# A change to a kernel

A Trainium2 kernel in Tile for eight cores. Each change is traced through the code before it is run; then its result is given, and at the end why.

## The inputs

From the reference program:

~~~python
kernel_name = 'mk_adj_resnorm_d4_adj_512_b93380'
~~~

The reference program's inputs, by name, type and shape, before any split over the cores:

~~~text
x: bfloat16 [2708, 512]
adj: bfloat16 [2708, 2708]
L0_gnn_W: bfloat16 [512, 512]
L0_gnn_b: bfloat16 [512]
L1_gnn_W_Q: bfloat16 [512, 512]
L1_gnn_W_K: bfloat16 [512, 512]
L1_gnn_W_V: bfloat16 [512, 512]
L2_gnn_Wq: bfloat16 [512, 512]
L2_gnn_bq: bfloat16 [512]
L2_gnn_Wk: bfloat16 [512, 512]
L2_gnn_bk: bfloat16 [512]
L2_gnn_Wv: bfloat16 [512, 512]
L2_gnn_bv: bfloat16 [512]
L3_gnn_W: bfloat16 [512, 512]
L3_gnn_b: bfloat16 [512]
~~~

## The kernel

This version passes the check below. Parts that the changes do not touch are left out, as marked.

~~~python
import math
from concourse import mybir
import concourse.bass as bass
from concourse.libnrt import PhysicalAddress
from concourse.masks import make_identity
from concourse.replica_groups import get_dma_mask_from_physical, logical_to_physical_core_id
F32 = mybir.dt.float32
BF = mybir.dt.bfloat16
HF = mybir.dt.float16
ALU = mybir.AluOpType
ACTF = mybir.ActivationFunctionType
AX = mybir.AxisListType
N = 2708
D = 512
R = 8
L = 339
W = (128, 128, 83)
O = (0, 128, 256)
T = 3
W2 = W[2]
W2L = N - (R - 1) * L - O[2]
REM = N - 2 * R * 128
KU = (R, R, -(-REM // 128))
KT = sum(KU)
KBASE = (0, R, 2 * R)
KL = REM - (KU[2] - 1) * 128
PAD = KT * 128 - N
CB = (0, R * 128, 2 * R * 128)
CW = (R * 128, R * 128, REM)
SL = D // R
ISQ = 1.0 / math.sqrt(D)
GROUPS = [list(range(8))]
MESH = ("core_a", "core_b", "hbm")
def input_shard_spec():
    return {
        "L0_gnn_W": (MESH, None),
        "L1_gnn_W_K": (MESH, None),
        "L2_gnn_Wk": (None, MESH),
        "L2_gnn_Wv": (MESH, None),
    }
def kernel(tc, ins, outs):
# ... lines 42 to 44 left out
    with (
# ... lines 46 to 48 left out
        tc.tile_pool(name="dram", bufs=1, space=bass.MemoryType.DRAM) as dram,
# ... lines 50 to 53 left out
    ):
        nc.scalar.preload_act_table_set("natural_log_exp_and_others")
        def load_w(key, name, tag, eng=nc.sync):
            pool, bufs = (big, 3) if tag == "PT" else (cst, 1)
            w = pool.tile([128, 4, D], BF, name=name, tag=tag, bufs=bufs)
            eng.dma_start(out=w[:], in_=ins[key].rearrange("(c p) d -> p c d", p=128))
            return w
        def load_s(eng, key, name):
            w = cst.tile([SL, D], BF, name=name)
            eng.dma_start(out=w[:], in_=ins[key][:, :])
            return w
        wks = load_s(nc.scalar, "L1_gnn_W_K", "wks")
        wq = load_w("L1_gnn_W_Q", "wq", "r0", nc.scalar)
        A = big.tile([128, T, N], BF, name="A")
# ... lines 68 to 74 left out
        X = [big.tile([128, KU[u], D], BF, name=f"X{u}", tag=f"V{u}") for u in range(T)]
        xr = x[0:R * L - L, :].rearrange("(r l) d -> l r d", l=L)
        def load_x(u, h):
            r0, r1 = (0, 4) if h == 0 else (4, 7)
            nc.sync.dma_start(out=X[u][:, r0:r1, :], in_=xr[O[u]:O[u] + 128, r0:r1, :])
            if h == 1:
                b = 7 * L + O[u]
                nc.sync.dma_start(out=X[u][:, 7, :], in_=x[b:b + 128, :])
        load_x(0, 0)
        nc.vector.memset(X[2][:, KU[2] - 1, :], 0.0)
        xl = big.tile([128, T, D], BF, name="xl")
        bb = cst.tile([128, 3, D], BF, name="bb")
        def behind(ap):
            gate = dram.tile([1, 1], F32, name="gate")
            nc.sync.dma_start(out=gate[:], in_=ap)
        def load_x2():
            for r in range(R):
                src, n, dst = r * L + O[2], (W2L if r == R - 1 else W2), r * W2
                while n:
                    k, p = divmod(dst, 128)
                    m = min(n, 128 - p)
                    nc.sync.dma_start(out=X[2][p:p + m, k, :], in_=x[src:src + m, :])
                    src, dst, n = src + m, dst + m, n - m
        def load_rest():
            nc.sync.dma_start(out=xl[:, 0:2, :], in_=x[bass.ds(row0, 256), :].rearrange("(t p) d -> p t d", p=128))
            nc.sync.dma_start(out=xl[0:W2L, 2, :], in_=x[bass.ds(row0 + O[2], W2L), :])
            nc.sync.dma_start(out=xl[W2L:W2, 2, :], in_=x[bass.ds(row4, W2 - W2L), :])
            for i, key in enumerate(("L0_gnn_b", "L2_gnn_bv", "L3_gnn_b")):
                nc.sync.dma_start(out=bb[:, i, :], in_=ins[key].rearrange("(o d) -> o d", o=1).to_broadcast([128, D]))
        idb = cst.tile([128, 128], BF, name="idb")
        make_identity(nc, idb[:])
        idh = cst.tile([128, 128], HF, name="idh")
        nc.gpsimd.tensor_copy(idh[:], idb[:])
        idf = cst.tile([128, 128], F32, name="idf")
        nc.gpsimd.tensor_copy(idf[:], idb[:])
        ones = cst.tile([1, 128], BF, name="ones")
        nc.vector.memset(ones[:], 1.0)
        onesf = cst.tile([1, 128], F32, name="onesf")
        nc.vector.memset(onesf[:], 1.0)
        eps = cst.tile([128, 2], F32, name="eps")
        nc.vector.memset(eps[:, 0:1], 1e-5)
        nc.vector.memset(eps[:, 1:2], 1e-8)
        w0t = cst.tile([128, 4, SL], BF, name="w0t")
        pack1 = cst.tile([128, 2 * SL + 1], F32, name="pack1")
        pack = cst.tile([128, 8, SL], BF, name="pack")
        dg = cst.tile([128, T, 2], F32, name="dg")
        nc.vector.memset(dg[:], 1.0)
        def spread(dst, src, pattern):
            with tc.collective(replica_groups=GROUPS, shared_outs=[dst], sems=1) as cc:
                inc = cc.remote_dma_broadcast_einops(dst, src, remote_sem=cc.sems[0], repeat=pattern)
                cc.wait_inc(cc.sems[0], inc, acquire=[dst])
        dve, act = nc.vector.tensor_copy, nc.scalar.copy
        Ar = big.tile([128, T, REM + PAD], BF, name="Ar")
        nc.vector.memset(Ar[:, :, REM:REM + PAD], 0.0)
        AT = big.tile([128, KT, L], BF, name="AT")
        SPLIT = 1000
        def degree(t):
            w = W[t]
            junk = wk.tile([128, N + PAD], BF, name="junk", tag="Pt")
            n = SPLIT if t == 2 else N
            nc.vector.tensor_scalar(out=junk[0:w, 0:n], in0=A[0:w, t, 0:n], scalar1=1.0, scalar2=0.0, op0=ALU.mult,
                                    op1=ALU.add, accum_out=dg[0:w, t, 0:1])
            if n < N:
                nc.scalar.activation(junk[0:w, n:N], A[0:w, t, n:N], ACTF.Copy, accum_out=dg[0:w, t, 1:2])
        def inv_sqrt_degree(t):
            if t == 2:
                nc.vector.tensor_tensor(out=dg[:, t, 0:1], in0=dg[:, t, 0:1], in1=dg[:, t, 1:2], op=ALU.add)
            nc.scalar.activation(lnd[:, t:t + 1], dg[:, t, 0:1], ACTF.Ln, bias=eps[:, 1:2])
            nc.scalar.activation(dis[:, t:t + 1], lnd[:, t:t + 1], ACTF.Exp, scale=-0.5)
        def pack_rest(t):
            w = W[t]
            nc.gpsimd.tensor_copy(Ar[0:w, t, 0:7 * W2].rearrange("p (r f) -> p r f", r=7),
                                  A[0:w, t, 0:7 * L].rearrange("p (r l) -> p r l", r=7)[:, :, O[2]:L])
            nc.gpsimd.tensor_copy(Ar[0:w, t, 7 * W2:REM], A[0:w, t, 7 * L + O[2]:N])
        def transpose_a(t, u, cp, pool=tpp):
            w = W[t]
            ps = pool.tile([128, R, 128], BF, name="tpA", tag={tpp: "tp", sp: "s", accp: "acc"}[pool])
            for j in range(KU[u]):
                src = A[0:w, t, j * L + O[u]:j * L + O[u] + 128] if u < 2 else Ar[0:w, t, j * 128:j * 128 + 128]
                nc.tensor.transpose(ps[:, j, 0:w], src, idb[0:w, 0:w])
            cp(AT[:, KBASE[u]:KBASE[u] + KU[u], O[t]:O[t] + w], ps[:, 0:KU[u], 0:w])
        def transpose_s(src, dst):
            ps = accp.tile([128, 4, SL], BF, name="tpS", tag="acc")
            for c in range(4):
                nc.tensor.transpose(ps[:, c, :], src[:, c * 128:(c + 1) * 128], idb[0:SL, 0:SL])
            nc.scalar.copy(dst, ps[:])
        wqt = big.tile([128, 4, D], BF, name="wqt", tag="PT", bufs=3)
        qs = cst.tile([128, 4], F32, name="qs")
        def transpose_q(c):
            ps = accp.tile([128, D], BF, name="tpW", tag="acc")
            for r in range(4):
                nc.tensor.transpose(ps[:, r * 128:(r + 1) * 128], wq[:, r, c * 128:(c + 1) * 128], idb[:])
            nc.scalar.activation(wqt[:, c, :], ps[:], ACTF.Copy, accum_out=qs[:, c:c + 1])
        dis = cst.tile([128, T], F32, name="dis")
        lnd = cst.tile([128, T], F32, name="lnd")
        disg = [cst.tile([128, R, 1], F32, name=f"disg{u}") for u in range(2)]
        disd = dram.tile([R, W2], F32, name="disd")
        disr = cst.tile([128, KU[2]], F32, name="disr")
        w0g = cst.tile([128, R, 4, SL], BF, name="w0g", tag="G2")
        wkt = cst.tile([128, 4, SL], BF, name="wkt")
        qb = wk.tile([128, 4, 128], BF, name="qb", tag="vl")
        g = {}
        def g1_mean():
            nc.gpsimd.tensor_scalar(out=qs[:], in0=qs[:], scalar1=-1.0 / D, scalar2=None, op0=ALU.mult)
            for c in range(4):
                nc.gpsimd.tensor_scalar(out=qb[:, c, :], in0=idb[:], scalar1=0.0, scalar2=qs[:, c:c + 1],
                                        op0=ALU.mult, op1=ALU.add)
        def g1_product():
            g["p"] = accp.tile([128, 4, SL], F32, name="gps", tag="acc")
            for m in range(4):
                for c in range(4):
                    nc.tensor.matmul(g["p"][:, m, :], lhsT=wqt[:, c, m * 128:(m + 1) * 128], rhs=wkt[:, c, :],
                                     start=(c == 0), stop=False)
                for c in range(4):
                    nc.tensor.matmul(g["p"][:, m, :], lhsT=qb[:, c, :], rhs=wkt[:, c, :], start=False, stop=(c == 3))
        def scale_x(k0, k1):
            for k in range(k0, k1):
                u = 0 if k < R else 1 if k < 2 * R else 2
                j, m = k - KBASE[u], KL if k == KT - 1 else 128
                s = disg[u][0:m, j, :] if u < 2 else disr[0:m, j:j + 1]
                nc.vector.tensor_scalar(out=X[u][0:m, j, :], in0=X[u][0:m, j, :], scalar1=s, scalar2=None,
                                        op0=ALU.mult)
        def xk(k, c):
            u = 0 if k < R else 1 if k < 2 * R else 2
            return X[u][:, k - KBASE[u], c * 128:(c + 1) * 128]
        with tc.collective(replica_groups=GROUPS, shared_outs=[disg[0][:], disg[1][:], disd[:]], sems=3) as cc:
            def send_dis(t):
                if t < 2:
                    return cc.remote_dma_broadcast_einops(disg[t][:], dis[:, t:t + 1], remote_sem=cc.sems[t],
                                                          repeat="R p f -> S p R f")
                return cc.remote_dma_broadcast_einops(disd[:], dis[0:W2, 2:3], remote_sem=cc.sems[2],
                                                      repeat="R p f -> S R (p f)")
# ... lines 207 to 242 left out
        def load_dis():
            nc.sync.dma_start(out=disr[:, 0:KU[2] - 1],
                                in_=dflat[0:(KU[2] - 1) * 128].rearrange("(k p) -> p k", p=128))
            nc.sync.dma_start(out=disr[0:KL, KU[2] - 1:KU[2]],
                                in_=dflat[(KU[2] - 1) * 128:REM].rearrange("(p k) -> p k", k=1))
        gm = cst.tile([128, 2], F32, name="gm")
        gx = cst.tile([1, 1], F32, name="gx")
        pack1g = cst.tile([128, R, 2 * SL + 1], F32, name="pack1g")
        def g1_absmax():
            nc.vector.tensor_reduce(out=gm[:, 0:1], in_=g["p"][:], op=ALU.max, axis=AX.XY, apply_absolute_value=True)
        def g1_max():
            g["m"] = accp.tile([128, 128], F32, name="mps", tag="acc")
            nc.tensor.matmul(g["m"][0:1, :], lhsT=gm[:, 0:1], rhs=idf[:], start=True, stop=True)
            nc.vector.tensor_reduce(out=gx[:], in_=g["m"][0:1, :], op=ALU.max, axis=AX.X)
            nc.vector.tensor_scalar(out=gx[:], in0=gx[:], scalar1=1e-30, scalar2=None, op0=ALU.max)
# ... lines 258 to 272 left out
        hps = [sp.tile([128, 256], F32, name="hps", tag="s") for c in range(4)]
        def hidden(k0, k1):
            for k in range(k0, k1):
                for c in range(4):
                    nc.tensor.matmul(hps[c][:], lhsT=xk(k, c), rhs=AT[:, k, 0:256],
                                     start=(k == 0), stop=(k == KT - 1))
# ... lines 279 to 287 left out
        wk2s = cst.tile([128, 4, SL], BF, name="wk2s")
        nc.sync.dma_start(out=wk2s[:], in_=ins["L2_gnn_Wk"].rearrange("(c p) s -> p c s", p=128))
        bq4 = cst.tile([4, 128], BF, name="bq4")
# ... lines 291 to 301 left out
        for t in range(T):
            r = wk.tile([128, D], F32, name="res")
            nc.vector.tensor_tensor(out=r[0:W[t], :], in0=xl[0:W[t], t, :], in1=bb[0:W[t], 0, :], op=ALU.add)
            res.append(r)
        h0 = big.tile([128, 4, L], BF, name="h0")
        for c in range(4):
            (dve, act)[c % 2](h0[:, c, 0:256], hps[c][:])
        G1 = cst.tile([128, 4, R, SL], HF, name="G1")
        smax = cst.tile([128, 2], F32, name="smax")
        ratio = cst.tile([128, R], F32, name="ratio")
        srs = pack1g[:, :, 2 * SL:2 * SL + 1]
        nc.vector.tensor_reduce(out=smax[:, 0:1], in_=srs, op=ALU.max, axis=AX.XY)
        sc1 = cst.tile([128, 1], F32, name="sc1")
        nsc1 = cst.tile([128, 1], F32, name="nsc1")
# ... lines 316 to 326 left out
        def layernorm(xp, t, odt, name, ebias=None, st=None):
            w = W[t]
            mv = wk.tile([128, 2], F32, name="mv")
            rs = wk.tile([128, 2], F32, name="rs")
            if st is None:
                st = wk.tile([128, 1, 6], F32, name="st")
                nc.vector.bn_stats(out=st[0:w, 0, :], in_=xp[0:w, :])
            nc.vector.bn_aggr(out=mv[0:w, :], in_=st[0:w, :, :].rearrange("p a b -> p (a b)"))
            nc.scalar.activation(rs[0:w, 0:1], mv[0:w, 1:2], ACTF.Ln,
                                 bias=eps[0:w, 0:1] if ebias is None else ebias)
            nc.scalar.activation(rs[0:w, 1:2], rs[0:w, 0:1], ACTF.Exp, scale=-0.5)
            def end():
                xn = wk.tile([128, D], odt, name=name, tag="x", bufs=6)
                nc.vector.tensor_scalar(out=xn[0:w, :], in0=xp[0:w, :], scalar1=mv[0:w, 0:1], scalar2=rs[0:w, 1:2],
                                        op0=ALU.subtract, op1=ALU.mult)
                return xn
            return end
        xs = {1: {}, 2: {}, 3: {}}
        hts = {1: {}, 2: {}, 3: {}}
        def transpose_x(layer, t):
            w = W[t]
            wp = w + w % 2
            ps = tpp.tile([128, 4, wp], HF, name="tpX", tag="tp")
            for c in range(4):
                nc.tensor.transpose(ps[:, c, 0:w], xs[layer][t][0:w, c * 128:(c + 1) * 128], idh[0:w, 0:w])
            ht = wk.tile([128, 4, w], HF, name="ht", tag=f"ht{t}", bufs=2)
            nc.scalar.copy(ht[:], ps[:, :, 0:w])
            hts[layer][t] = ht
        def project(ht, t, w):
            ps = sp.tile([128, D], F32, name="pj", tag="s")
            for c in range(4):
                nc.tensor.matmul(ps[0:W[t], :], lhsT=ht[:, c, :], rhs=w(c), start=(c == 0), stop=(c == 3))
            return ps
        Hs, Vs, tts, vls = {}, {}, {}, {}
        def send_h(layer, u):
            H = big.tile([128, R, 4, W[u]], HF, name=f"H{layer}{u}", tag=f"H{u}")
            Hs[layer, u] = H
            spread(H[:], hts[layer][u][:], "R p c f -> S p R c f")
        def send_v(layer, u):
            if layer not in Vs:
                Vs[layer] = [big.tile([128, KU[i], D], BF, name=f"V{layer}{i}", tag=f"{'H' if layer == 3 else 'V'}{i}")
                             for i in range(T)]
            V, vl = Vs[layer], vls[layer, u]
            if u < 2:
                spread(V[u][:], vl[:], "R p f -> S p R f")
                return
            nc.vector.memset(V[2][:, KU[2] - 1, :], 0.0)
            vd = dram.tile([R * W2, D], BF, name="vd")
            spread(vd[:], vl[0:W2, :], "R p f -> S (R p) f")
            n = (KU[2] - 1) * 128
            nc.sync.dma_start(out=V[2][:, 0:KU[2] - 1, :], in_=vd[0:n, :].rearrange("(k p) d -> p k d", p=128))
            nc.sync.dma_start(out=V[2][0:KL, KU[2] - 1, :], in_=vd[n:REM, :])
        G2 = cst.tile([128, 4, R, SL], BF, name="G2")
        crl = cst.tile([1, SL], F32, name="crl")
        crow = cst.tile([128, 4], F32, name="crow")
        crd = dram.tile([R, SL], F32, name="crd")
        packg = cst.tile([128, R, 8, SL], BF, name="packg")
        def left(layer, t):
            w, ht = W[t], hts[layer][t]
            ps = accp.tile([128, 4, w], F32, name="tt", tag="acc")
            for c in range(4):
                for k in range(4):
                    gk = (G1 if layer == 1 else G2)[:, k, 2 * c:2 * c + 2, :]
                    nc.tensor.matmul(ps[:, c, :], lhsT=gk, rhs=ht[:, k, :], start=(k == 0), stop=(k == 3))
            tt = wk.tile([128, 4, w], HF if layer == 1 else BF, name="tt", tag=f"tt{t}", bufs=1)
            if layer == 1:
                act(tt[:], ps[:])
            else:
                nc.vector.scalar_tensor_tensor(out=tt[:], in0=ps[:], scalar=ISQ / 2,
                                               in1=crow[:].unsqueeze(2).to_broadcast([128, 4, w]),
                                               op0=ALU.mult, op1=ALU.add)
            tts[layer, t] = tt
        def values(layer, t):
            w = W[t]
            ps = project(hts[layer][t], t, (lambda c: wv[:, c, :]) if layer == 1 else (lambda c: packg[:, :, c, :]))
            vl = wk.tile([128, D], BF, name="vl")
            if layer == 1:
                nc.scalar.copy(vl[0:w, :], ps[0:w, :])
            else:
                nc.vector.tensor_tensor(out=vl[0:w, :], in0=ps[0:w, :], in1=bb[0:w, 1, :], op=ALU.add)
            vls[layer, t] = vl
        def end0(t):
            w = W[t]
            ps = sp.tile([128, D], F32, name="y0", tag="s")
            for c in range(4):
                nc.tensor.matmul(ps[0:w, :], lhsT=h0[:, c, O[t]:O[t] + w], rhs=w0g[:, :, c, :],
                                 start=(c == 0), stop=(c == 3))
            xp = wk.tile([128, D], F32, name="xp", bufs=2)
            nc.vector.scalar_tensor_tensor(out=xp[0:w, :], in0=ps[0:w, :], scalar=dis[0:w, t:t + 1],
                                           in1=res[t][0:w, :], op0=ALU.mult, op1=ALU.add)
            return xp
        hp2 = accp.tile([128, 4, W2], F32, name="hp2", tag="acc")
        def hidden2(c):
            for k in range(KT):
                nc.tensor.matmul(hp2[:, c, :], lhsT=xk(k, c), rhs=AT[:, k, O[2]:L],
                                 start=(k == 0), stop=(k == KT - 1))
# ... lines 423 to 430 left out
        send_h(1, 0)
        xs[1][1] = layernorm(xp1, 1, HF, "x1")()
        hidden2(3)
        act(h0[:, :, O[2]:L], hp2[:])
        left(1, 0)
        transpose_x(1, 1)
        send_h(1, 1)
        xp2 = end0(2)
        cnt = cst.tile([128, T], F32, name="cnt")
        deg1 = cst.tile([128, T], F32, name="deg1")
        dege = cst.tile([128, T], F32, name="dege")
        cnt2 = cst.tile([128, T, 2], F32, name="cnt2")
        nc.vector.memset(cnt2[:], 1.0)
        db = big.tile([128, T, D], BF, name="db", tag="xl")
        crs = {}
        def count(t):
            w = W[t]
            for h in range(2):
                junk = big.tile([128, N // 2], BF, name="S", bufs=3)
                nc.vector.tensor_scalar(out=junk[0:w, :], in0=A[0:w, t, h * N // 2:(h + 1) * N // 2], scalar1=0.0,
                                        scalar2=0.0, op0=ALU.not_equal, op1=ALU.add, accum_out=cnt2[0:w, t, h:h + 1])
        def count_end():
            nc.vector.tensor_tensor(out=cnt[:], in0=cnt2[:, :, 0], in1=cnt2[:, :, 1], op=ALU.add)
            nc.vector.tensor_scalar(out=cnt[:], in0=cnt[:], scalar1=1.0, scalar2=None, op0=ALU.max)
            nc.vector.tensor_scalar(out=deg1[:], in0=cnt[:], scalar1=1.0, scalar2=None, op0=ALU.add)
            nc.vector.tensor_tensor(out=dege[:], in0=cnt[:], in1=cnt[:], op=ALU.mult)
            nc.vector.tensor_scalar(out=dege[:], in0=dege[:], scalar1=1e-5, scalar2=None, op0=ALU.mult)
            for t in range(T):
                nc.vector.tensor_scalar(out=db[:, t, :], in0=bb[:, 2, :], scalar1=cnt[:, t:t + 1], scalar2=None,
                                        op0=ALU.mult)
        class Attention:
            def __init__(self, layer, groups):
                self.layer, self.groups = layer, groups
                self.Pt = [wk.tile([128, N + PAD], BF, name="Pt") for t in range(T)]
                for p in self.Pt:
                    nc.vector.memset(p[:, N:N + PAD], 0.0)
                self.mx = [wk.tile([128, 6], F32, name="mx") for t in range(T)]
                self.nm = [wk.tile([128, T], F32, name="nm") for t in range(T)]
                self.sm = [wk.tile([128, T], F32, name="sm") for t in range(T)]
                self.fs = [wk.tile([128, T], F32, name="f") for t in range(T)]
                self.rss = [wk.tile([128, 5], F32, name="ss") for t in range(T)]
                self.PT = {}
            def scores(self, i, t):
                layer, w, u = self.layer, W[t], self.groups[i]
                H, Pt, mx, nm, sm, fs = Hs[layer, u], self.Pt[t], self.mx[t], self.nm[t], self.sm[t], self.fs[t]
                S = big.tile([128, R * 128], F32, name="S", bufs=3)
                for g in range(2):
                    ps = sp.tile([128, 4, W[u]], F32, name="sps", tag="s")
                    for c in range(4):
                        nc.tensor.matmul(ps[0:w, :, :], lhsT=tts[layer, t][:, c, :], rhs=H[:, 4 * g:4 * g + 4, c, :],
                                         start=(c == 0), stop=(c == 3))
                    if u < 2:
                        src = ps[0:w, :, :]
                        if g == 0:
                            av = A[0:w, t, 0:4 * L].rearrange("p (r l) -> p r l", r=4)[:, :, O[u]:O[u] + 128]
                        else:
                            av = A[0:w, t, O[u] + 4 * L - 211:O[u] + 4 * L - 211 + 4 * L].rearrange(
                                "p (r l) -> p r l", r=4)[:, :, 211:L]
                        sv = S[0:w, g * 512:g * 512 + 512].rearrange("p (r f) -> p r f", r=4)
                    else:
                        c0 = g * 4 * W2
                        c1 = min(c0 + 4 * W2, REM)
                        src = ps[0:w, :, :].rearrange("p r f -> p (r f)")[:, 0:c1 - c0]
                        av = Ar[0:w, t, c0:c1]
                        sv = S[0:w, c0:c1]
                    nc.vector.tensor_tensor_reduce(
                        out=sv, in0=src, in1=av, scale=1.0 if layer == 1 else 2.0, scalar=-3.0e38,
                        op0=ALU.mult if layer == 1 else ALU.add, op1=ALU.max,
                        accum_out=mx[0:w, 2 * i + g:2 * i + g + 1])
                nu = nm[0:w, i:i + 1]
                neg = wk.tile([128, 6], F32, name="neg")
                nc.vector.tensor_scalar(out=neg[0:w, 0:2 * i + 2], in0=mx[0:w, 0:2 * i + 2],
                                        scalar1=nsc1[0:w, :] if layer == 1 else -1.0, scalar2=3.0e38, op0=ALU.mult,
                                        op1=ALU.min, accum_out=nu)
                if i == T - 1:
                    nc.scalar.activation(fs[0:w, :], nm[0:w, :], ACTF.Exp, bias=nu, scale=-1.0)
                nc.scalar.activation(Pt[0:w, CB[u]:CB[u] + CW[u]], S[0:w, 0:CW[u]], ACTF.Exp, bias=nu,
                                     scale=sc1[0:w, :] if layer == 1 else 1.0, accum_out=sm[0:w, i:i + 1])
            def total(self, t):
                w, ss = W[t], self.rss[t]
                nc.vector.tensor_tensor_reduce(out=ss[0:w, 0:T], in0=self.sm[t][0:w, :], in1=self.fs[t][0:w, :],
                                               scale=1.0, scalar=0.0, op0=ALU.mult, op1=ALU.add,
                                               accum_out=ss[0:w, 3:4])
                nc.vector.reciprocal(ss[0:w, 4:5], ss[0:w, 3:4])
                nc.vector.tensor_scalar(out=ss[0:w, 0:T], in0=self.fs[t][0:w, :], scalar1=ss[0:w, 4:5], scalar2=None,
                                        op0=ALU.mult)
            def transpose_p(self, t, i, cp):
                w, u = W[t], self.groups[i]
                if i == 0:
                    self.PT[t] = big.tile([128, KT, w], BF, name="PT", bufs=3)
                PT = self.PT[t]
                ps = tpp.tile([128, R, w + w % 2], BF, name="tpP", tag="tp")
                for j in range(KU[u]):
                    k = KBASE[u] + j
                    nc.tensor.transpose(ps[:, j, 0:w], self.Pt[t][0:w, k * 128:k * 128 + 128], idb[0:w, 0:w])
                cp(PT[:, KBASE[u]:KBASE[u] + KU[u], :], ps[:, 0:KU[u], 0:w])
            def add(self, xp, ps, t, i):
                w = W[t]
                nc.vector.scalar_tensor_tensor(out=xp[0:w, :], in0=ps, scalar=self.rss[t][0:w, i:i + 1],
                                               in1=(xs[self.layer][t] if i == 0 else xp)[0:w, :], op0=ALU.mult,
                                               op1=ALU.add)
            def apply(self, t, hooks, pool=(accp, "acc")):
                w, V = W[t], Vs[self.layer]
                xp = wk.tile([128, D], F32, name="xp", bufs=2)
                k = 0
                for i, u in enumerate(self.groups):
                    pv = pool[0].tile([128, D], F32, name="pv", tag=pool[1])
                    for j in range(KU[u]):
                        nc.tensor.matmul(pv[0:w, :], lhsT=self.PT[t][:, KBASE[u] + j, :], rhs=V[u][:, j, :],
                                         start=(j == 0), stop=(j == KU[u] - 1))
                        for hook in hooks.get(k, ()):
                            hook()
                        k += 1
                    self.add(xp, pv[0:w, :], t, i)
                return xp
            def apply_short(self, t, hooks, pool=(accp, "acc")):
                w, V = W[t], Vs[self.layer]
                xp = wk.tile([128, D], F32, name="xp", bufs=2)
                k, obs = 0, []
                def back(i):
                    ps = tpp.tile([128, 4, 128], BF, name="tpO", tag="tp")
                    for c in range(4):
                        nc.tensor.transpose(ps[0:w, c, :], obs[i][:, c, :], idb[:])
                    self.add(xp, ps[0:w, :, :].rearrange("p c f -> p (c f)"), t, i)
                for i, u in enumerate(self.groups):
                    pv = pool[0].tile([128, 4, w], F32, name="pvt", tag=pool[1])
                    for c in range(4):
                        for j in range(KU[u]):
                            nc.tensor.matmul(pv[:, c, :], lhsT=V[u][:, j, c * 128:(c + 1) * 128],
                                             rhs=self.PT[t][:, KBASE[u] + j, :], start=(j == 0), stop=(j == KU[u] - 1))
                    ob = wk.tile([128, 4, w], BF, name="ob", tag="ob", bufs=2)
                    act(ob[:], pv[:])
                    obs.append(ob)
                    for _ in range(KU[u]):
                        for hook in hooks.get(k, ()):
                            hook()
                        k += 1
                    if i:
                        back(i - 1)
                return lambda: (back(T - 1), xp)[1]
            def norm(self, xp, t):
                xs[self.layer + 1][t] = layernorm(xp, t, HF, f"x{self.layer + 1}")()
            def finish(self, tiles, after):
                tp, nl = self.transpose_p, self.layer + 1
                a, b, c = tiles
                self.scores(1, a)
                self.scores(2, a)
                self.scores(1, b)
                tp(a, 0, dve)
                self.scores(2, b)
                tp(a, 1, act)
                self.scores(1, c)
                tp(a, 2, dve)
                self.total(a)
                self.scores(2, c)
                tp(b, 0, dve)
                late = {}
                free = (sp, "s")
                def run(t, hooks, *pool):
                    if t == 2:
                        end = self.apply_short(t, hooks, *pool)
                        late[0] = lambda: layernorm(end(), t, HF, f"x{nl}")
                    else:
                        xp = self.apply(t, hooks, *pool)
                        xs[nl][t] = layernorm(xp, t, HF, f"x{nl}")()
                def next_rows(t, n):
                    first, last = (14, 17) if t != 2 else (15, 18)
                    hooks = {first: [lambda: transpose_x(nl, t)], last: [lambda: after(t)]}
                    if t == 2:
                        def begin():
                            late[1] = late[0]()
                        def end():
                            xs[nl][t] = late[1]()
                        hooks[2], hooks[6] = [begin], [end]
                    return hooks
                def merge(*ds):
                    return {k: [f for d in ds for f in d.get(k, ())] for d in ds for k in d}
                run(a, {2: [lambda: tp(b, 1, act)], 7: [lambda: tp(b, 2, act), lambda: self.total(b)],
                        12: [lambda: tp(c, 0, act)], 17: [lambda: tp(c, 1, act)]})
                run(b, merge(next_rows(a, 0), {4: [lambda: tp(c, 2, act), lambda: self.total(c)]}), free)
                return self.apply(c, next_rows(b, 1), free)
        values(1, 0)
        norm2 = layernorm(xp2, 2, HF, "x1")
        left(1, 1)
        xs[1][2] = norm2()
        count(0)
        count(1)
# ... lines 618 to 620 left out
        bqp = tpp.tile([128, 4], BF, name="bqp", tag="tp")
        nc.tensor.transpose(bqp[:], bq4[:], idb[0:4, 0:4])
        bqt = cst.tile([128, 4], BF, name="bqt")
        act(bqt[:], bqp[:])
        transpose_s(wvs, pack[:, 0:4, :])
        g2 = sp.tile([128, 4, SL], F32, name="g2", tag="s")
        for m in range(4):
            for c in range(4):
                nc.tensor.matmul(g2[:, m, :], lhsT=w2q[:, c, m * 128:(m + 1) * 128], rhs=wk2s[:, c, :],
                                 start=(c == 0), stop=(c == 3))
        act(pack[:, 4:8, :], g2[:])
        crp = accp.tile([128, SL], F32, name="crp", tag="acc")
        for c in range(4):
            nc.tensor.matmul(crp[0:1, :], lhsT=bqt[:, c:c + 1], rhs=wk2s[:, c, :], start=(c == 0), stop=(c == 3))
        nc.scalar.mul(crl[:], crp[0:1, :], ISQ / 2)
        at = Attention(1, (0, 1, 2))
        at.scores(0, 0)
        count(2)
        left(1, 2)
        values(1, 2)
        for u in range(T):
            send_v(1, u)
        spread(packg[:], pack[:], "R p c f -> S p R c f")
        nc.gpsimd.tensor_copy(G2[:], packg[:, :, 4:8, :].rearrange("p r c f -> p c r f"))
        spread(crd[:], crl[:], "R p f -> S R (p f)")
        nc.sync.dma_start(out=crow[:], in_=crd[:, :].rearrange("r f -> (r f)").rearrange("(c p) -> p c", p=128))
        at.scores(0, 1)
        at.scores(0, 2)
        count_end()
        w3 = load_w("L3_gnn_W", "w3", "r0")
        xp1 = at.finish((0, 2, 1), lambda t: send_h(2, t))
        norm1 = layernorm(xp1, 1, HF, "x2")
        left(2, 0)
        xs[2][1] = norm1()
        values(2, 0)
        left(2, 2)
        transpose_x(2, 1)
        send_h(2, 1)
        values(2, 2)
        at = Attention(2, (0, 2, 1))
        at.scores(0, 0)
        at.scores(0, 2)
        left(2, 1)
        values(2, 1)
        for u in (0, 2, 1):
            send_v(2, u)
        at.scores(0, 1)
        dxs = {}
        def begin3(t):
            w = W[t]
            ps = project(hts[3][t], t, lambda c: w3[:, c, :])
            vl = wk.tile([128, D], BF, name="vl")
            act(vl[0:w, :], ps[0:w, :])
            vls[3, t] = vl
            cr = wk.tile([128, D], BF, name="cr")
            if w < 128:
                nc.vector.memset(cr[:], 0.0)
            nc.vector.scalar_tensor_tensor(out=cr[0:w, :], in0=ps[0:w, :], scalar=deg1[0:w, t:t + 1],
                                           in1=db[0:w, t, :], op0=ALU.mult, op1=ALU.add)
            crs[t] = cr
            dx = wk.tile([128, D], F32, name="dx", tag="res")
            nc.scalar.activation(dx[0:w, :], xs[3][t][0:w, :], ACTF.Copy, scale=cnt[0:w, t:t + 1])
            dxs[t] = dx
            send_v(3, t)
        def begin3_last(t):
            cr = wk.tile([128, D], BF, name="cr")
            vl = wk.tile([128, D], BF, name="vl")
            dx = wk.tile([128, D], F32, name="dx", tag="res")
            V, d = Vs[3][t], [slice(0, 256), slice(256, 512)]
            ps = [accp.tile([128, 256], F32, name="pj", tag="acc") for h in range(2)]
            for h in range(2):
                for c in range(4):
                    nc.tensor.matmul(ps[h][:], lhsT=hts[3][t][:, c, :], rhs=w3[:, c, d[h]], start=(c == 0), stop=(c == 3))
                act(vl[:, d[h]], ps[h][:])
            with tc.collective(replica_groups=GROUPS, shared_outs=[V[:]], sems=2) as cc:
                for h in range(2):
# ... lines 697 to 705 left out
        avs = [[sp.tile([128, 256], F32, name="av", tag="s") for h in range(2)] for t in range(2)]
        order = (2, 0, 1)
        def pool3(u, t, hooks={}):
            for j in range(KU[u]):
                for h in range(2):
                    nc.tensor.matmul(avs[t][h][:], lhsT=AT[:, KBASE[u] + j, O[t]:O[t] + 128],
                                     rhs=Vs[3][u][:, j, h * 256:h * 256 + 256],
                                     start=(u == order[0] and j == 0), stop=False)
                if j in hooks:
                    hooks[j]()
        def pool3_last(u, t, h):
            d = slice(h * 256, h * 256 + 256)
            nc.tensor.matmul(avs[t][h][:], lhsT=idb[:], rhs=crs[t][:, d], start=False, stop=False)
            for j in range(KU[u]):
                nc.tensor.matmul(avs[t][h][:], lhsT=AT[:, KBASE[u] + j, O[t]:O[t] + 128], rhs=Vs[3][u][:, j, d],
                                 start=False, stop=(j == KU[u] - 1))
        Og = [big.tile([W[u], R, D], BF, name=f"O{u}", tag=f"V{u}") for u in range(T)]
# ... lines 723 to 728 left out
        def short3(us, c):
            d = slice(c * 128, c * 128 + 128)
            pts[c] = accp.tile([128, W2], F32, name="avt", tag="acc")
            if us[0] == order[0]:
                nc.tensor.matmul(pts[c][:], lhsT=crs[2][:, d], rhs=idb[:, 0:W2], start=True, stop=False)
            for u in us:
                for j in range(KU[u]):
                    nc.tensor.matmul(pts[c][:], lhsT=Vs[3][u][:, j, d], rhs=AT[:, KBASE[u] + j, O[2]:L],
                                     start=False, stop=(u == order[-1] and j == KU[u] - 1))
        orr = out[0:(R - 1) * L, :].rearrange("(r l) d -> l r d", l=L)
        os = {}
        with tc.collective(replica_groups=GROUPS, shared_outs=[o[:] for o in Og], sems=T) as cc:
            back = [tpp.tile([128, 2, 128], BF, name="tpO", tag="tp") for h in range(2)]
            ob = wk.tile([128, 4, W2], BF, name="ob", tag="ob", bufs=2)
            sth = [wk.tile([128, 2, 6], F32, name="sth") for t in range(T)]
            xps = {}
            def last3(c):
                short3(order, c)
                nc.scalar.activation(ob[:, c, :], pts[c][:], ACTF.Relu)
            def turn(c):
                nc.tensor.transpose(back[c // 2][0:W2, c % 2, :], ob[:, c, :], idb[:])
            def half(t, h):
                d, w = slice(h * 256, h * 256 + 256), W[t]
                if not h:
                    xps[t] = wk.tile([128, D], F32, name="xp", bufs=2)
                if t < 2:
                    nc.vector.scalar_tensor_tensor(out=xps[t][:, d], in0=avs[t][h][:], scalar=0.0, in1=dxs[t][:, d],
                                                   op0=ALU.max, op1=ALU.add)
                else:
                    nc.vector.tensor_tensor(out=xps[t][0:w, d], in0=back[h][0:w, :, :].rearrange("p c f -> p (c f)"),
                                            in1=dxs[t][0:w, d], op=ALU.add)
                nc.vector.bn_stats(out=sth[t][0:w, h, :], in_=xps[t][0:w, d])
            def norm3(t):
                return layernorm(xps[t], t, BF, "xo", dege[0:W[t], t:t + 1], sth[t])
# ... lines 763 to 785 left out
            for arm in tc.SwitchCoreId([mybir.EngineType.Pool]):
                rank = arm.logical % R
                def core(r):
                    return logical_to_physical_core_id(arm.logical - rank + r, arm.node_id_4)
                to = PhysicalAddress.from_phys(core(0), node_id=arm.node_id_4)
                if not rank:
                    cc.wait_entry_barrier(synchronizes=[o[:] for o in Og])
                for t in range(T):
                    if rank:
                        cc.remote_dma(Og[t][:, rank, :], os[t][0:W[t], :], remote_sem=cc.sems[t], pid=to.pnc,
                                      routing_id=to.rid, dma_engine_mask=get_dma_mask_from_physical(arm.pa.phys, to.phys))
                    else:
                        total = sum(get_dma_mask_from_physical(core(r), to.phys).bit_count() for r in range(1, R))
                        cc.wait_inc(cc.sems[t], total, acquire=[Og[t][:]])
        with tc.If(pid == 0):
            def store_own(t):
                nc.sync.dma_start(out=out[O[t]:O[t] + W[t], :], in_=os[t][0:W[t], :])
            def store_others(t):
                if t < 2:
                    b = O[t] + 128
                    rows = out[b:b + (R - 1) * L, :].rearrange("(r l) d -> l r d", l=L)[L - 128:L, :, :]
                    nc.sync.dma_start(out=rows, in_=Og[t][:, 1:R, :])
                    return
                nc.sync.dma_start(out=orr[O[t]:O[t] + W[t], 1:R - 1, :], in_=Og[t][:, 1:R - 1, :])
                base = (R - 1) * L + O[t]
                nc.sync.dma_start(out=out[base:base + W2L, :], in_=Og[t][0:W2L, R - 1, :])
            store_own(0)
            store_own(1)
            store_others(0)
            store_own(2)
            store_others(1)
            store_others(2)
~~~

## The check

Each version is built for the chip and then run in the instruction-level simulator with its race detector on. The run must end, and the outputs must be finite and agree with the reference within bounds. A version can fail by a data race, a semaphore race, a deadlock, NaN or inf, wrong values, a read of memory that it has not written, or a refusal by the build. The simulator fills memory that was never written with NaN and refuses most reads of bytes that still belong to an earlier tile. Tile gives a tile its slot at its first write; tiles of one tag take their slots in the order in which the code first writes them, while other ready work may be reordered; a deadlock over slots is found when the kernel is built. The race detector takes semaphore waits and drains, with what follows from them, as order. Queue order serves between TensorE's matmuls and transposes, except in the row-tile case below; on another engine it does not order a compute instruction's write after an earlier compute instruction's read, whatever the distance. It also counts as data races, when nothing orders them, two engines on one PSUM bank and 32-partition quadrant, reads included; two matmuls from different row tiles of one tiling mode into one bank and quadrant; and two Pool instructions in which different Q7 cores both read or both write the same 16 partitions, the cores being counted from each operand's start partition. A wait on an engine's compute instruction covers its earlier compute instructions. Most reads of SBUF or PSUM bytes last written under another tensor's name are refused, padding included.

## Change 1, to the kernel above

~~~diff
--- before.py
+++ after.py
@@ -130,7 +130,7 @@
         SPLIT = 1000
         def degree(t):
             w = W[t]
-            junk = wk.tile([128, N + PAD], BF, name="junk", tag="Pt")
+            junk = wk.tile([128, N + PAD], BF, name="junk", tag="Pt", bufs=2)
             n = SPLIT if t == 2 else N
             nc.vector.tensor_scalar(out=junk[0:w, 0:n], in0=A[0:w, t, 0:n], scalar1=1.0, scalar2=0.0, op0=ALU.mult,
                                     op1=ALU.add, accum_out=dg[0:w, t, 0:1])
@@ -359,9 +359,14 @@
             return ps
         Hs, Vs, tts, vls = {}, {}, {}, {}
         def send_h(layer, u):
-            H = big.tile([128, R, 4, W[u]], HF, name=f"H{layer}{u}", tag=f"H{u}")
-            Hs[layer, u] = H
-            spread(H[:], hts[layer][u][:], "R p c f -> S p R c f")
+            if u < 2:
+                H = big.tile([128, R, 4, W[u]], HF, name=f"H{layer}{u}", tag=f"H{u}")
+                spread(H[:], hts[layer][u][:], "R p c f -> S p R c f")
+                Hs[layer, u] = H[:].rearrange("p r c f -> p c r f")
+            else:
+                H = big.tile([128, 4, R, W2], HF, name=f"H{layer}{u}", tag=f"H{u}")
+                spread(H[:], hts[layer][u][:], "R p c f -> S p c R f")
+                Hs[layer, u] = H[:]
         def send_v(layer, u):
             if layer not in Vs:
                 Vs[layer] = [big.tile([128, KU[i], D], BF, name=f"V{layer}{i}", tag=f"{'H' if layer == 3 else 'V'}{i}")
@@ -458,18 +463,64 @@
             for t in range(T):
                 nc.vector.tensor_scalar(out=db[:, t, :], in0=bb[:, 2, :], scalar1=cnt[:, t:t + 1], scalar2=None,
                                         op0=ALU.mult)
+        peak = cst.tile([128, T, W2], F32, name="peak")
+        peakb = cst.tile([128, 128], BF, name="peakb")
+        nc.vector.memset(peakb[:], 0.0)
+        peakr = cst.tile([128, 1], F32, name="peakr")
+        peakd = cst.tile([128, W2], BF, name="peakd")
+        onesb = cst.tile([128, 128], BF, name="onesb")
+        nc.vector.memset(onesb[:], 1.0)
         class Attention:
             def __init__(self, layer, groups):
                 self.layer, self.groups = layer, groups
-                self.Pt = [wk.tile([128, N + PAD], BF, name="Pt") for t in range(T)]
+                self.Pt = [wk.tile([128, N + PAD], BF, name="Pt", bufs=2) for t in range(2)]
                 for p in self.Pt:
                     nc.vector.memset(p[:, N:N + PAD], 0.0)
-                self.mx = [wk.tile([128, 6], F32, name="mx") for t in range(T)]
-                self.nm = [wk.tile([128, T], F32, name="nm") for t in range(T)]
-                self.sm = [wk.tile([128, T], F32, name="sm") for t in range(T)]
-                self.fs = [wk.tile([128, T], F32, name="f") for t in range(T)]
+                self.mx = [wk.tile([128, 6], F32, name="mx") for t in range(2)]
+                self.nm = [wk.tile([128, T], F32, name="nm") for t in range(2)]
+                self.sm = [wk.tile([128, T], F32, name="sm") for t in range(2)]
+                self.fs = [wk.tile([128, T], F32, name="f") for t in range(2)]
                 self.rss = [wk.tile([128, 5], F32, name="ss") for t in range(T)]
-                self.PT = {}
+                self.PT = {2: big.tile([128, KT, W2], BF, name="PT", bufs=3)}
+                self.ST = big.tile([128, KT, W2], F32, name="ST")
+                nc.vector.memset(self.ST[:, KT - 1, :], -3.0e38)
+            def scores_short(self, i):
+                layer, u, tt, ST = self.layer, self.groups[i], tts[self.layer, 2], self.ST
+                H = Hs[layer, u].rearrange("p c r f -> p c (r f)") if u == 2 else Hs[layer, u]
+                op = ALU.mult if layer == 1 else ALU.add
+                for k0, k1 in ((0, 4), (4, KU[u])):
+                    ps = sp.tile([128, 4, W2], F32, name="spt", tag="s")
+                    for k in range(k0, k1):
+                        m = KL if KBASE[u] + k == KT - 1 else 128
+                        for c in range(4):
+                            nodes = H[:, c, k, :] if u < 2 else H[:, c, k * 128:k * 128 + m]
+                            nc.tensor.matmul(ps[0:m, k - k0, :], lhsT=nodes, rhs=tt[:, c, :], start=(c == 0),
+                                             stop=(c == 3))
+                    a, b = KBASE[u] + k0, KBASE[u] + k1
+                    if b == KT:
+                        b -= 1
+                        nc.vector.tensor_tensor(out=ST[0:KL, b, :], in0=ps[0:KL, k1 - 1 - k0, :],
+                                                in1=AT[0:KL, b, O[2]:L], op=op)
+                    nc.vector.tensor_tensor(out=ST[:, a:b, :], in0=ps[:, 0:b - a, :], in1=AT[:, a:b, O[2]:L], op=op)
+                nc.vector.tensor_reduce(out=peak[:, i, :], in_=ST[:, KBASE[u]:KBASE[u] + KU[u], :].rearrange("p k f -> p f k"),
+                                        op=ALU.max, axis=AX.X)
+                if i:
+                    nc.vector.tensor_tensor(out=peakb[:, 0:W2] if i == T - 1 else peak[:, i, :], in0=peak[:, i, :],
+                                            in1=peak[:, i - 1, :], op=ALU.max)
+            def peak_rows(self):
+                ps = accp.tile([128, 128], BF, name="pkt", tag="acc")
+                nc.tensor.transpose(ps[:], peakb[:], idb[:])
+                nc.vector.tensor_reduce(out=peakr[:], in_=ps[:], op=ALU.max, axis=AX.X)
+                nc.vector.tensor_scalar(out=peakd[:], in0=idb[:, 0:W2], scalar1=peakr[:], scalar2=None, op0=ALU.mult)
+            def exp_short(self):
+                ps = accp.tile([128, W2], F32, name="pkb", tag="acc")
+                nc.tensor.matmul(ps[:], lhsT=onesb[:], rhs=peakd[:], start=True, stop=True)
+                for u in self.groups:
+                    part = self.ST[:, KBASE[u]:KBASE[u] + KU[u], :]
+                    nc.vector.tensor_tensor(out=part, in0=part, in1=ps[:].unsqueeze(1).to_broadcast([128, KU[u], W2]),
+                                            op=ALU.subtract)
+                    nc.scalar.activation(self.PT[2][:, KBASE[u]:KBASE[u] + KU[u], :], part, ACTF.Exp,
+                                         scale=sc1[:] if self.layer == 1 else 2.0)
             def scores(self, i, t):
                 layer, w, u = self.layer, W[t], self.groups[i]
                 H, Pt, mx, nm, sm, fs = Hs[layer, u], self.Pt[t], self.mx[t], self.nm[t], self.sm[t], self.fs[t]
@@ -477,7 +528,7 @@
                 for g in range(2):
                     ps = sp.tile([128, 4, W[u]], F32, name="sps", tag="s")
                     for c in range(4):
-                        nc.tensor.matmul(ps[0:w, :, :], lhsT=tts[layer, t][:, c, :], rhs=H[:, 4 * g:4 * g + 4, c, :],
+                        nc.tensor.matmul(ps[0:w, :, :], lhsT=tts[layer, t][:, c, :], rhs=H[:, c, 4 * g:4 * g + 4, :],
                                          start=(c == 0), stop=(c == 3))
                     if u < 2:
                         src = ps[0:w, :, :]
@@ -544,46 +595,50 @@
                     self.add(xp, pv[0:w, :], t, i)
                 return xp
             def apply_short(self, t, hooks, pool=(accp, "acc")):
-                w, V = W[t], Vs[self.layer]
-                xp = wk.tile([128, D], F32, name="xp", bufs=2)
-                k, obs = 0, []
-                def back(i):
+                w, V, PT = W[t], Vs[self.layer], self.PT[t]
+                ks = [(u, j) for u in self.groups for j in range(KU[u])]
+                done = 0
+                pv = pool[0].tile([128, 4, w], F32, name="pvt", tag=pool[1])
+                for c in range(4):
+                    for n, (u, j) in enumerate(ks):
+                        nc.tensor.matmul(pv[:, c, :], lhsT=V[u][:, j, c * 128:(c + 1) * 128], rhs=PT[:, KBASE[u] + j, :],
+                                         start=(n == 0), stop=(n == KT - 1))
+                    while done < KT * (c + 1) // 4:
+                        for hook in hooks.get(done, ()):
+                            hook()
+                        done += 1
+                sums = tpp.tile([128, 1], F32, name="sums", tag="tp")
+                for k in range(KT):
+                    nc.tensor.matmul(sums[0:w, :], lhsT=PT[:, k, :], rhs=onesb[:, 0:1], start=(k == 0), stop=(k == KT - 1))
+                ob = wk.tile([128, 4, w], BF, name="ob", tag="ob", bufs=2)
+                act(ob[:], pv[:])
+                nc.vector.reciprocal(self.rss[t][0:w, 0:1], sums[0:w, :])
+                def end():
+                    xp = wk.tile([128, D], F32, name="xp", bufs=2)
                     ps = tpp.tile([128, 4, 128], BF, name="tpO", tag="tp")
                     for c in range(4):
-                        nc.tensor.transpose(ps[0:w, c, :], obs[i][:, c, :], idb[:])
-                    self.add(xp, ps[0:w, :, :].rearrange("p c f -> p (c f)"), t, i)
-                for i, u in enumerate(self.groups):
-                    pv = pool[0].tile([128, 4, w], F32, name="pvt", tag=pool[1])
-                    for c in range(4):
-                        for j in range(KU[u]):
-                            nc.tensor.matmul(pv[:, c, :], lhsT=V[u][:, j, c * 128:(c + 1) * 128],
-                                             rhs=self.PT[t][:, KBASE[u] + j, :], start=(j == 0), stop=(j == KU[u] - 1))
-                    ob = wk.tile([128, 4, w], BF, name="ob", tag="ob", bufs=2)
-                    act(ob[:], pv[:])
-                    obs.append(ob)
-                    for _ in range(KU[u]):
-                        for hook in hooks.get(k, ()):
-                            hook()
-                        k += 1
-                    if i:
-                        back(i - 1)
-                return lambda: (back(T - 1), xp)[1]
+                        nc.tensor.transpose(ps[0:w, c, :], ob[:, c, :], idb[:])
+                    self.add(xp, ps[0:w, :, :].rearrange("p c f -> p (c f)"), t, 0)
+                    return xp
+                return end
             def norm(self, xp, t):
                 xs[self.layer + 1][t] = layernorm(xp, t, HF, f"x{self.layer + 1}")()
             def finish(self, tiles, after):
                 tp, nl = self.transpose_p, self.layer + 1
+                self.scores_short(1)
+                self.scores_short(2)
+                self.scores(1, 0)
+                self.peak_rows()
+                self.scores(2, 0)
+                self.exp_short()
+                tp(0, 0, dve)
+                self.scores(1, 1)
+                tp(0, 1, act)
+                tp(0, 2, dve)
+                self.total(0)
+                self.scores(2, 1)
+                tp(1, 0, dve)
                 a, b, c = tiles
-                self.scores(1, a)
-                self.scores(2, a)
-                self.scores(1, b)
-                tp(a, 0, dve)
-                self.scores(2, b)
-                tp(a, 1, act)
-                self.scores(1, c)
-                tp(a, 2, dve)
-                self.total(a)
-                self.scores(2, c)
-                tp(b, 0, dve)
                 late = {}
                 free = (sp, "s")
                 def run(t, hooks, *pool):
@@ -593,7 +648,7 @@
                     else:
                         xp = self.apply(t, hooks, *pool)
                         xs[nl][t] = layernorm(xp, t, HF, f"x{nl}")()
-                def next_rows(t, n):
+                def next_rows(t):
                     first, last = (14, 17) if t != 2 else (15, 18)
                     hooks = {first: [lambda: transpose_x(nl, t)], last: [lambda: after(t)]}
                     if t == 2:
@@ -603,12 +658,9 @@
                             xs[nl][t] = late[1]()
                         hooks[2], hooks[6] = [begin], [end]
                     return hooks
-                def merge(*ds):
-                    return {k: [f for d in ds for f in d.get(k, ())] for d in ds for k in d}
-                run(a, {2: [lambda: tp(b, 1, act)], 7: [lambda: tp(b, 2, act), lambda: self.total(b)],
-                        12: [lambda: tp(c, 0, act)], 17: [lambda: tp(c, 1, act)]})
-                run(b, merge(next_rows(a, 0), {4: [lambda: tp(c, 2, act), lambda: self.total(c)]}), free)
-                return self.apply(c, next_rows(b, 1), free)
+                run(a, {2: [lambda: tp(1, 1, act)], 12: [lambda: tp(1, 2, act), lambda: self.total(1)]})
+                run(b, next_rows(a), free)
+                return self.apply(c, next_rows(b), free)
         values(1, 0)
         norm2 = layernorm(xp2, 2, HF, "x1")
         left(1, 1)
@@ -645,7 +697,7 @@
         spread(crd[:], crl[:], "R p f -> S R (p f)")
         nc.sync.dma_start(out=crow[:], in_=crd[:, :].rearrange("r f -> (r f)").rearrange("(c p) -> p c", p=128))
         at.scores(0, 1)
-        at.scores(0, 2)
+        at.scores_short(0)
         count_end()
         w3 = load_w("L3_gnn_W", "w3", "r0")
         xp1 = at.finish((0, 2, 1), lambda t: send_h(2, t))
@@ -659,7 +711,7 @@
         values(2, 2)
         at = Attention(2, (0, 2, 1))
         at.scores(0, 0)
-        at.scores(0, 2)
+        at.scores_short(0)
         left(2, 1)
         values(2, 1)
         for u in (0, 2, 1):
@@ -812,6 +864,6 @@
             store_own(0)
             store_own(1)
             store_others(0)
+            store_others(1)
             store_own(2)
-            store_others(1)
             store_others(2)
~~~

### Trace

1. The hunks in order.
 - `degree`: the junk tile of tag "Pt" gets `bufs=2`.
 - `send_h`: the u=2 tile becomes `[128, 4, R, W2]` with pattern "S p c R f"; for u<2 a rearranged view is stored.
 - New constants: `peak`, `peakb`, `peakr`, `peakd`, `onesb`.
 - `Attention.__init__`: two Pt, mx, nm, sm and f tiles; `PT[2]` and `ST` in `big`.
 - New `scores_short`, `peak_rows`, `exp_short`, using tags "s" and "acc".
 - `scores`: the index order of H.
 - `apply_short`: one accumulation over 22 blocks, a `sums` tile in tag "tp", xp created in `end`.
 - `finish`: new order, `merge` dropped, hooks rearranged.
 - Two callers use `scores_short(0)`.
 - Two stores change places at the tail.

2. Constants: REM = 2708-2048 = 660, KU = (8,8,6), KT = 22, KL = 660-640 = 20, PAD = 108, W2 = 83, W2L = 79. KBASE = (0,8,16).

3. Tag "Pt" with two slots. Three junk tiles are written in `degree`; each is only written, so the third takes the first's slot once that write ends. Attention 1 writes Pt[0] and Pt[1] by memset. Attention 2's memsets need layer 1's transposes finished: `tp(0,0..2)`, `tp(1,0)`, and the hooks `tp(1,1)` and `tp(1,2)` at 2 and 12 of `run(a)`. All stand before `Attention(2, ...)`, so no cycle arises.

4. H layout. For u<2 the view "p r c f -> p c r f" makes `H[:, c, 4*g:4*g+4, :]` the same bytes as the old `H[:, 4g:4g+4, c, :]`. For u=2 rank r's source [128,4,83] lands at `[:, c, r, :]`, so column r*83+f of chunk c is that rank's row f. Ar uses the same numbering: 7*83+79 = 660. Both patterns come from one `spread` whose wait acquires the whole dst. Whether the einops helper takes R after c is not printed; other uses put R at different places, and `wait_inc` uses the returned `inc`.

5. `scores_short`, first trip (i=0, u=0): k 0..3, m=128, `nodes = H[:, c, k, :]` is [128,128] and `tt[:, c, :]` is [128,83], giving nodes by queries. ps is 4*83*4 = 1328 bytes, inside a bank. Does `start` for k=1 damage k=0? It clears bits and no data, and k=0's group is complete by then; the skill's PSUM page states this. AT[p, k, 256+f] holds A[f, node], with node k*339+p for u=0, the same node.

6. Last trip (u=2, k0=4, k1=6): k=5 has m=20, columns 640:660 of the merged `(r f)` view. a=20, b=22 becomes 21. `ST[0:20, 21, :]` takes `ps[0:20, 1, :]`, and `ST[:, 20:21]` takes `ps[:, 0:1]`. Are rows 20..127 of block 21 unwritten? `memset(self.ST[:, KT - 1, :], -3.0e38)` wrote them. Unwritten PSUM rows are not read, since block 1 is read only at 0:20.

7. Peaks. Each `tensor_reduce` gives a maximum over blocks per partition and query. i=1 folds peak[0] in; i=2 writes peakb[:,0:83], whose other columns were memset to 0. In layer 2, groups (0,2,1), b==KT occurs at i=1; no difference. The -3e38 values lose to real blocks 16..20 of the same partition.

8. `peak_rows`: the bf16 transpose goes to a bf16 PSUM tile; the maximum along the free axis gives one value per query in peakr. peakd is a diagonal [128,83]. `onesb.T @ peakd` puts query f's peak in column f of every partition. Rounding peakb to bf16 shifts every score of one query equally, and `sums` divides by the same exponentials, so it cancels. Could a bad shift overflow? The error is at most a 2^-8 fraction of the scaled peak, so overflow would need scaled scores in the tens of thousands.

9. `exp_short`: one PSUM operand, one SBUF operand, so VectorE's limit holds; the zero-step broadcast resembles `crow[:].unsqueeze(2).to_broadcast`. The scale is sc1 or 2.0: the old layer 2 form was 2*(ps+A), and 2*(ST-peak) agrees. The padding gives -3e38*2 = -inf inside ScalarE's affine. The skill's ScalarE page says exp maps -Inf to 0, and nothing infinite is stored: ST stays about -3e38, PT is 0. Layer 1 does likewise, or a large negative, for any ordinary sc1.

10. `apply_short`. Each c runs 22 matmuls with start at n=0 and stop at n=21; hooks run between complete groups. `done` limits are 5, 11, 16, 22, so hook 14 comes after c=2 and hook 17 after c=3. For b=2 the hooks are `transpose_x(nl, 0)` and `after(0)`, with xs[nl][0] set by `run(a)`. `sums` is [83,1] in its own bank; the padded PT rows are 0, and V's padded rows were memset. `rss[2][:,0:1]` is written by the reciprocal before `add(..., 0)` reads column 0. The residual is added once.

11. xp with two slots. `end()` now runs at hook 2 of apply(1), after that apply's `wk.tile` call but before its first write at the end of the first group. Slots come at first write: a's xp was released by its layernorm, then b's, then c's. No cycle follows.

12. PT with three slots: first writes go PT[2] in `exp_short`, then PT[0], PT[1]; layer 2 repeats it after the layer 1 reads. ss order: total(0), total(1), rss[2], equal to the creation order. ST's second life begins after `exp_short` of layer 1.

13. Data order across calls. tts[1,2] comes from `left(1, 2)` before `scores_short(0)`; tts[2,2] from `left(2, 2)`, also before. Hs[2,1] is sent before layer 2's finish. H tag reuse by `after(0)` falls after all H reads in finish. Could a peer overwrite H early? The spread is a collective with `shared_outs`, and the new reads are traced on the stored view of the same tile. The layer 2 finish call lies outside the printed lines; (0,2,1) fits the hard-coded 0 and 1.

14. PSUM conflicts: each new reader follows its writer through a traced tile. All new matmuls contract over 128 partitions, so no row tiles differ. pkt and pkb are released by DVE reads that need nothing later on PE.

15. Space. Added: ST 22*83*4 = 7304, peak 996, and about 700 for the rest. Removed: one Pt slot, 5632. Net growth is about 3.4 KB; the left-out tiles prevent a full total. The printed tiles alone come near the limit, so a refusal remains possible.

16. Stores: `store_others(1)` and `store_own(2)` write different rows of out from different tiles, and the exchange alters no dependence.

17. Weighing. No printed line leads to a fault. The riskiest new access is the read of ST's last block, closed by the memset in `__init__`; the padding's exponent closes with exp(-inf)=0. What remains is SBUF space, then the new einops order. The forecast is a pass.

Verdict before the run: it passes the check (chance of passing: 77 in 100).

### Result

The version produced NaN or inf.

~~~text
concourse.bass_interp.WorkerFailure: Worker process crashed during simulation: 1 (exit code 1), 2 (exit code 1), 3 (exit code 1), 4 (exit code 1), 5 (exit code 1), 6 (exit code 1), 7 (exit code 1), 8 (exit code 1)
Worker 1 raised bass_rust.NonfiniteError: dt.float32@ST_1524_set+1328:[[1826, 128], [1, 498]]_scaled_and_biased has 8964 nonfinite elements, 14.0625%
(The other workers' errors are in this exception's `raised`, and on stderr.)
~~~

## Trying a fix

The message names the scaled input of an activation on `ST` at offset 1328 = 16*83, with row 22*83 = 1826 and 498 = 6*83 columns: the third group in `exp_short`. Its 8964 nonfinite elements are 108*83, rows 20..127 of block 21, which only the memset to -3.0e38 fills. Subtracting the peak leaves about -3.0e38; scale 2.0 gives -6e38, past fp32's 3.4e38, hence -inf. In layer 1 any `sc1` above about 1.13 does likewise; the message does not tell the layer. Step 9 saw the -inf but took it as harmless because Exp maps it to 0, whereas the check refuses it before the function. A repair through the padding's value needs one that stays finite after scaling, yet loses every maximum and exponentiates to 0. The memset is the one place serving both layers.

~~~diff
--- before.py
+++ after.py
@@ -484,5 +484,5 @@
                 self.PT = {2: big.tile([128, KT, W2], BF, name="PT", bufs=3)}
                 self.ST = big.tile([128, KT, W2], F32, name="ST")
-                nc.vector.memset(self.ST[:, KT - 1, :], -3.0e38)
+                nc.vector.memset(self.ST[:, KT - 1, :], -1.0e30)
             def scores_short(self, i):
                 layer, u, tt, ST = self.layer, self.groups[i], tts[self.layer, 2], self.ST
~~~

With -1.0e30, layer 2's scaled padding is -2e30, finite, and its exponential is 0. Layer 1 stays finite for any `sc1` below about 3e8 and still gives 0 unless `sc1` is absurdly small. Real scores remain far above -1e30, so the peaks are unchanged. No tile, count or order changes. `sc1` rests on left-out lines, and later code, above all layer 2's second use of the tiles, may hold a fault that this one hid; both weigh moderately. Chance of passing: 85 in 100.

The patched version passed the check.

The run confirms that a padding of -1.0e30 passes the scaled-input test and leaves the outputs within bounds; the patched version was not run on a chip. The patch cures the fault and gives up no part of the change. It does not show which layer failed; the operand named is that of `u` = 2, which `exp_short` takes third in layer 1 but second in layer 2, so "the third group" fits layer 1 only. "The memset is the one place serving both layers" is false: `exp_short` serves both too and could have kept the padding rows out of Exp.

## Why change 1 failed

The deciding rule comes from the message: the simulator tests an activation's scaled and biased input, not only what is stored. A value that is finite in SBUF and gives a finite result can still fail between the two.

Before the change no padding of the scores met that test. The 83-row tile was scored by `scores`, whose Exp reads just `S[0:w, 0:CW[u]]`, and `CW[2]` is `REM` = 660, the real columns. The change turned the layout, so that nodes lie on partitions, and the last block's padding became rows inside the operand of Exp.

On a chip the ScalarE page of the Trainium skill gives exp(-Inf) = 0, measured, so only the checker objects.

The trace in hindsight. Step 9 went wrong. It computed the deciding value, "-3e38*2 = -inf inside ScalarE's affine", and closed it with "nothing infinite is stored". That took for granted that only stored results are tested; the check's wording lists NaN or inf as a failure without limiting it to outputs. The skill's exp(-Inf) = 0 describes the chip's result and could not close a question about the check. The printed code was enough to see the infinity, though not that the check tests it there.

Step 17's "No printed line leads to a fault" was false for the same reason: it repeated the closure as "closes with exp(-inf)=0" and ranked space and the einops order as the remaining risks; the patched version kept that order and passed.

Step 10's "padded PT rows are 0" holds in layer 1 only if `sc1` is not vanishingly small, a condition that step 9 put as "any ordinary sc1" and step 10 did not repeat. Step 6, which found the padding rows of block 21 and the memset that fills them, holds.

To carry over. When a padding sentinel near the fp32 limit is moved into an operand that an activation scales, carry it through every scale and bias it meets and keep the result finite. A function that maps -inf to 0 does not satisfy a check on the scaled input.
